# A change to a kernel

A Trainium2 kernel in raw Bass. Each change is traced through the code before it is run; then its result is given, and at the end why.

## The inputs

The reference program's inputs, by name, type and shape:

~~~text
x: float32 [32, 64, 256]
ctx_2048: float32 [32, 64, 256]
mask_BxS2_ik0: int32 [32, 64]
L0_xattn_q_w: float32 [256, 256]
L0_xattn_q_b: float32 [256]
L0_xattn_kv_w: float32 [256, 512]
L0_xattn_kv_b: float32 [512]
L0_xattn_out_w: float32 [256, 256]
L0_xattn_out_b: float32 [256]
L0_xattn_postnorm_w: float32 [256]
L0_xattn_mlp_w1: float32 [256, 1024]
L0_xattn_mlp_b1: float32 [1024]
L0_xattn_mlp_w2: float32 [1024, 256]
L0_xattn_mlp_b2: float32 [256]
L1_xattn_ln1_w: float32 [256]
L1_xattn_ln1_b: float32 [256]
L1_xattn_ln2_w: float32 [256]
L1_xattn_ln2_b: float32 [256]
L1_xattn_maa_x: float32 [256]
L1_xattn_maa_w: float32 [256]
L1_xattn_maa_k: float32 [256]
L1_xattn_maa_v: float32 [256]
L1_xattn_maa_r: float32 [256]
L1_xattn_maa_g: float32 [256]
L1_xattn_maa_w1: float32 [256, 160]
L1_xattn_maa_w2: float32 [5, 32, 256]
L1_xattn_time_decay: float32 [256]
L1_xattn_decay_w1: float32 [256, 64]
L1_xattn_decay_w2: float32 [64, 256]
L1_xattn_faaaa: float32 [32, 8, 1]
L1_xattn_Wr: float32 [256, 256]
L1_xattn_Wk: float32 [256, 256]
L1_xattn_Wv: float32 [256, 256]
L1_xattn_Wg: float32 [256, 256]
L1_xattn_Wo: float32 [256, 256]
L1_xattn_gn_w: float32 [256]
L1_xattn_gn_b: float32 [256]
L1_xattn_fmaa_k: float32 [256]
L1_xattn_fmaa_r: float32 [256]
L1_xattn_fWk: float32 [256, 256]
L1_xattn_fWr: float32 [256, 256]
L1_xattn_fWv: float32 [256, 256]
~~~

## The kernel

This version passes the check below. Parts that the changes do not touch are left out, as marked.

~~~python
from contextlib import ExitStack
import numpy as np
import concourse.bass as bass
from concourse import mybir
B, L, C = 32, 64, 256
KEYS = 2 * L
NH0, DH = 16, 16
NH1, S = 32, 8
F = 4 * C
MAA = 5
DM, DD = 32, 64
P = 128
H = C // P
GB = 4
T = GB * L
TT = T // P
GROUPS = B // GB
R = 4
NS = (GB // 2) * R
FC = F // P
EPS0, EPS1 = 1e-6, 1e-5
MASKED = -1e30
BANK_USES = [
# ... lines 24 to 32 left out
BANK_OF = {use: (b, k, len(uses)) for b, uses in enumerate(BANK_USES) for k, use in enumerate(uses)}
MIX_ORDER = (2, 1, 3, 0, 4)
SETUP = 7
def build(nc, io):
    f32, f32r = mybir.dt.float32, mybir.dt.float32r
    bf16, i32 = mybir.dt.bfloat16, mybir.dt.int32
    ALU, ACT, AX = mybir.AluOpType, mybir.ActivationFunctionType, mybir.AxisListType
    mult, add, sub, amax = ALU.mult, ALU.add, ALU.subtract, ALU.max
    with ExitStack() as ctx:
        def sb(name, shape, dt=f32):
            return ctx.enter_context(nc.sbuf_tensor(name, shape, dt))
        def seqs_of_halves(t):
            return t[:, :, :].rearrange("p h (b l) -> p h b l", l=L)
        def sem(name):
            return ctx.enter_context(nc.semaphore(name))
# ... lines 48 to 85 left out
        v_z = sb("v_z", [P, GB, H * R, 4, DH])
        nmax = sb("nmax", [P, NS, 4])
        den = sb("den", [P, NS, 4])
        rden = sb("rden", [P, NS, 4])
        prob = sb("prob", [P, 4, 4, KEYS])
        prob_T = sb("prob_T", [P, GB // 2, R, 4, P])
# ... lines 92 to 117 left out
        NR = 3
        state = sb("state", [P, NR, H * T])
        rs = sb("rs", [P, NR, H * T])
# ... lines 121 to 128 left out
        bank = [ctx.enter_context(nc.psum_tensor(f"bank{b}", [P, 512], f32)) for b in range(8)]
        bank_full = [sem(f"bank_full{b}") for b in range(8)]
        bank_free = [sem(f"bank_free{b}") for b in range(8)]
        def psum(use):
            return bank[BANK_OF[use][0]]
        def first(g):
            return isinstance(g, int) and g == 0
        def full(eng, use, g):
            b, k, n = BANK_OF[use]
            eng.wait_ge(bank_full[b], g * n + (k + 1))
        def room(eng, use, g):
            b, k, n = BANK_OF[use]
            if not first(g) or k:
                eng.wait_ge(bank_free[b], g * n + k)
        def taken(eng, use, g):
            b, k, n = BANK_OF[use]
            eng.wait_ge(bank_free[b], g * n + (k + 1))
        def filled(ins, use):
            ins.then_inc(bank_full[BANK_OF[use][0]], 1)
        def freed(ins, use):
            ins.then_inc(bank_free[BANK_OF[use][0]], 1)
# ... lines 150 to 163 left out
        s0_done, state_done, rs_done = sem("s0_done"), sem("state_done"), sem("rs_done")
# ... lines 165 to 167 left out
        def seqs(ap):
            return ap.rearrange("p (a l) -> p a l", l=L)
# ... lines 170 to 172 left out
        SMALL = [(b1, "b1"), (rows, "rows"), (cols, "cols"), (parity, "parity")]
# ... lines 174 to 180 left out
            def load_h(g):
                if not first(g):
                    full(sp, "v1", g - 1)
                sp.dma_start(h_T[:, :, :, :], io["h_T"][bass.ds(g, 1), :, :].rearrange(
                    "g p (h b k) -> p (g h) b k", h=H, b=GB)).then_inc(h_in, 16)
            def load_mask(g):
                if not first(g):
                    sp.wait_ge(mask_done, g)
                sp.dma_start(mask_i[:, :, :], io["mask"][:, bass.ds(g * GB, GB), :].broadcast_to([P, GB, L])).then_inc(mask_in, 16)
            def load_x(g):
                if not first(g):
                    taken(sp, "out", g - 1)
                sp.dma_start(x_tok[:, :, :], io["x"][bass.ds(g * T, T), :].rearrange(
                    "(t p) c -> p t c", p=P)).then_inc(x_in, 16)
            def store(g):
                sp.wait_ge(o_done, g + 1)
                sp.dma_start(io["out"][bass.ds(g * T, T), :].rearrange("(t p) c -> p t c", p=P),
                             o[:, :, :]).then_inc(out_done, 16)
# ... lines 199 to 217 left out
        def _(pe):
            mm = nc.tensor.matmul
            def project_T(use, w, x, g):
                room(pe, use, g)
                for m in range(H):
                    for k in range(H):
                        last = mm(psum(use)[:, m * T:(m + 1) * T], w[:, k, m * P:(m + 1) * P], x[:, k, :],
                                  start=k == 0, stop=k == H - 1)
                filled(last, use)
            def project_tok(use, x, w, g):
                room(pe, use, g)
                for t in range(TT):
                    for k in range(H):
                        last = mm(psum(use)[:, t * C:(t + 1) * C], x[:, k, t * P:(t + 1) * P], w[:, k, :],
                                  start=k == 0, stop=k == H - 1)
                filled(last, use)
            def turn(use, x, g):
                room(pe, use, g)
                for t in range(TT):
                    for h in range(H):
                        last = nc.tensor.transpose(psum(use)[:, h * T + t * P:h * T + (t + 1) * P],
                                                   x[:, t, h * P:(h + 1) * P], ident[:, :])
                filled(last, use)
            def q_proj(g):
                pe.wait_ge(h_in, g * 16 + 16)
                room(pe, "q", g)
                for m in range(H):
                    for k in range(H):
                        last = mm(psum("q")[:, m * T:(m + 1) * T], q_w[:, k, m * P:(m + 1) * P],
                                  h_T[:, k, :, L:KEYS], start=k == 0, stop=k == H - 1)
                filled(last, "q")
            def k_proj(m, g):
                room(pe, f"k{m}", g)
                for k in range(H):
                    last = mm(psum(f"k{m}")[:, :], k_w[:, k, m * P:(m + 1) * P], h_T[:, k, :, :],
                              start=k == 0, stop=k == H - 1)
                filled(last, f"k{m}")
            def v_proj(n, g):
                room(pe, f"v{n}", g)
                for j in range(2):
                    for k in range(H):
                        last = mm(psum(f"v{n}")[:, j * C:(j + 1) * C], h_T[:, k, 2 * n + j, :], v_w[:, k, :],
                                  start=k == 0, stop=k == H - 1)
                filled(last, f"v{n}")
            def scores(n, g):
                bp, r = n // R, n % R
                if n == 0:
                    taken(pe, "q", g)
                    taken(pe, "k0", g)
                    taken(pe, "k1", g)
                    pe.wait_ge(mask_done, g + 1)
                room(pe, f"s{n}", g)
                out = psum(f"s{n}")
                for j in range(4):
                    b, h = 2 * bp + j // 2, j % 2
                    mm(out[:, j * P:(j + 1) * P], q_T[32 * r:32 * r + 32, h, b, :, :],
                       k_T[32 * r:32 * r + 32, h, b, :], start=j == 0, stop=False, skip_group_check=True)
                filled(mm(out[:, :], ones[32 * r:32 * r + 1, :], mask[32 * r:32 * r + 1, 2 * bp:2 * bp + 2, :]
                          .unsqueeze(2).broadcast_to([1, 2, H, KEYS]), start=False, stop=True,
                          skip_group_check=True), f"s{n}")
            def turn_probs(n, g):
                pe.wait_ge(prob_done, g * NS + n + 1)
                room(pe, f"p{n}", g)
                for j in range(4):
                    last = nc.tensor.transpose(psum(f"p{n}")[:, j * P:(j + 1) * P], prob[:, n % 4, j, :], ident[:, :])
                filled(last, f"p{n}")
            def attend(bp, g):
                taken(pe, f"p{R * bp + 2}", g)
                taken(pe, f"p{R * bp + 3}", g)
                if bp:
                    taken(pe, "v1", g)
                room(pe, f"o{bp}", g)
                for j in range(4):
                    b, h = 2 * bp + j // 2, j % 2
                    c = h * P + (j // 2) * L
                    for par in range(2):
                        for r in range(R):
                            last = mm(psum(f"o{bp}")[32 * r:32 * r + 32, c:c + L],
                                      v_z[:, b, h * R + r, 2 * par:2 * par + 2, :],
                                      prob_T[:, bp, r, j, par * L:(par + 1) * L], start=par == 0, stop=par == 1)
                filled(last, f"o{bp}")
            def out_proj(g):
                taken(pe, "o1", g)
                project_tok("out", att_T, out_w, g)
            def turn_norm(g):
                pe.wait_ge(nrm_done, g + 1)
                turn("norm", nrm, g)
            def mlp_up(n, g):
                if n == 0:
                    taken(pe, "norm", g)
                room(pe, f"m{n}", g)
                for j in range(2):
                    c = (2 * n + j) * P
                    for k in range(H):
                        last = mm(psum(f"m{n}")[:, j * T:(j + 1) * T], w1[:, k, c:c + P], n_T[:, k, :],
                                  start=k == 0, stop=k == H - 1)
                filled(last, f"m{n}")
            def mlp_down(t, g):
                if t == 0:
                    room(pe, "mlp", g)
                for k in range(FC):
                    if t == 0 and k % 2 == 0:
                        taken(pe, f"m{k // 2}", g)
                    last = mm(psum("mlp")[:, t * C:(t + 1) * C], hid[:, k, t * P:(t + 1) * P], w2[:, k, :],
                              start=k == 0, stop=k == FC - 1)
                if t == TT - 1:
                    filled(last, "mlp")
            def turn_xa(g):
                pe.wait_ge(xh_done[0], g + 1)
                turn("xa", xh, g)
            def maa(g):
                pe.wait_ge(xx_done, g + 1)
                room(pe, "maa", g)
                for k in range(H):
                    mm(psum("maa")[:, 0:T], maa_w1[:, k, 0:P], xx[:, k, :], start=k == 0, stop=k == H - 1)
                for k in range(H):
                    last = mm(psum("maa")[0:DM, T:2 * T], maa_w1[:, k, P:P + DM], xx[:, k, :],
                              start=k == 0, stop=k == H - 1)
                filled(last, "maa")
            def mix(f, g):
                if f == MIX_ORDER[0]:
                    taken(pe, "maa", g)
                room(pe, f"mix{f}", g)
                for h in range(H):
                    if f < 4:
                        w, x = maa_w2[32 * f:32 * f + 32, h * P:(h + 1) * P], th[32 * f:32 * f + 32, :]
                    else:
                        w, x = maa_w2g[:, h * P:(h + 1) * P], thg[:, :]
                    last = mm(psum(f"mix{f}")[:, h * T:(h + 1) * T], w, x, start=True, stop=True)
                filled(last, f"mix{f}")
            def decay1(g):
                pe.wait_ge(mixed_done, g * MAA + MIX_ORDER.index(0) + 1)
                room(pe, "decay1", g)
                for k in range(H):
                    last = mm(psum("decay1")[0:DD, 0:T], decay_w1[:, k, :], mixed[:, 0, k, :],
                              start=k == 0, stop=k == H - 1)
                filled(last, "decay1")
            def decay2(g):
                taken(pe, "decay1", g)
                room(pe, "decay2", g)
                for h in range(H):
                    last = mm(psum("decay2")[:, h * T:(h + 1) * T], decay_w2[:, h * P:(h + 1) * P], d1[:, :],
                              start=True, stop=True)
                filled(last, "decay2")
            def proj(use, f, w, g):
                pe.wait_ge(mixed_done, g * MAA + MIX_ORDER.index(f) + 1)
                project_T(use, w, mixed[:, f, :, :], g)
            def v_centred(g):
                taken(pe, "v", g)
                room(pe, "vc", g)
                mm(psum("vc")[:, :], centre[:, :], v_hi[:, :], start=True, stop=False)
                filled(mm(psum("vc")[:, :], centre[:, :], v_lo[:, :], start=False, stop=True), "vc")
            def bonus_sum(g):
                pe.wait_ge(ruk_done, g + 1)
                room(pe, "bonus", g)
                filled(mm(psum("bonus")[:, :], block[:, :], ruk[:, :, :], start=True, stop=True), "bonus")
            def v_rep(t, g):
                room(pe, f"vr{t}", g)
                mm(psum(f"vr{t}")[:, :], rep[:, t, :], v_hi[:, :], start=True, stop=False)
                filled(mm(psum(f"vr{t}")[:, :], rep[:, t, :], v_lo[:, :], start=False, stop=True), f"vr{t}")
            def y_sum(t, g):
                pe.wait_ge(rs_done, g * S + t + 1)
                if t == 0:
                    room(pe, "y", g)
                last = mm(psum("y")[:, :], fold[:, t, :], rs[:, t % NR, :], start=t == 0, stop=t == S - 1)
                if t == S - 1:
                    filled(last, "y")
            def variance(g):
                pe.wait_ge(sq_done, g + 1)
                room(pe, "var", g)
                n = P // S
                for t in range(TT):
                    for h in range(H):
                        c = (t * H + h) * n
                        last = mm(psum("var")[:, c:c + n], sq[:, h, t * P:(t + 1) * P], mean16[:, :],
                                  start=True, stop=True)
                filled(last, "var")
            def turn_rstd(g):
                pe.wait_ge(gwide_done, g + 1)
                room(pe, "rstd", g)
                for t in range(TT):
                    for h in range(H):
                        last = nc.tensor.transpose(psum("rstd")[:, h * T + t * P:h * T + (t + 1) * P],
                                                   g_wide[:, t, h * P:(h + 1) * P], ident[:, :])
                filled(last, "rstd")
            def w_out(g):
                pe.wait_ge(z_done, g + 1)
                project_tok("wo", z, wo, g)
            def turn_xc(g):
                pe.wait_ge(xh_done[1], g + 1)
                turn("xc", xh2, g)
            def ffn_key(g):
                pe.wait_ge(xkr_done, g + 1)
                project_T("fk", fwk, xk2, g)
            def ffn_value(g):
                pe.wait_ge(kk_done, g + 1)
                project_tok("fv", kk, fwv, g)
            def both(g0, g1, g2):
                a, b, c = (g is not None for g in (g0, g1, g2))
                if a: q_proj(g0); k_proj(0, g0); v_proj(0, g0); k_proj(1, g0)
                if b: turn_xa(g1)
                if a: v_proj(1, g0)
                if b: maa(g1)
                for n in range(NS + 3):
                    if a and n < NS: scores(n, g0)
                    if c and n == 0: w_out(g2)
                    if b and n == 3: proj("k", 1, wk, g1)
                    if b and n == 4: proj("r", 3, wr, g1)
                    if b and n < MAA: mix(MIX_ORDER[n], g1)
                    if b and n == 2: proj("v", 2, wv, g1)
                    if c and n == 2: turn_xc(g2)
                    if b and n == 5: decay1(g1)
                    if c and n == 5: ffn_key(g2)
                    if a and n >= 3: turn_probs(n - 3, g0)
                    if b and n == 6: decay2(g1); proj("g", 4, wg, g1)
                    if c and n == 6: project_tok("fr", xr2, fwr, g2)
                    if b and n == 7: v_centred(g1)
                    if c and n == 7: ffn_value(g2)
                    if a and n == R + 3: attend(0, g0)
                    if b and n == 8: bonus_sum(g1); v_rep(0, g1)
                    if b and n == 9: v_rep(1, g1); v_rep(2, g1)
                    if b and n == 10: y_sum(0, g1); v_rep(3, g1)
                if a: attend(1, g0)
                if b: y_sum(1, g1); v_rep(4, g1)
                if a: out_proj(g0)
                for t in range(2, S):
                    if b:
                        y_sum(t, g1)
                        if t + 3 < S: v_rep(t + 3, g1)
                    if a and t == 3: turn_norm(g0)
                    if a and 4 <= t < 7: mlp_up(t - 4, g0)
                    if a and t == 6: mlp_up(3, g0)
                if a: mlp_down(0, g0)
                if b: variance(g1)
                if a: mlp_down(1, g0)
                if b: turn_rstd(g1)
            pe.wait_ge(l0_w, 16 * (len(L0_LOADS) + len(L0_LATER)))
            pe.wait_ge(setup, SETUP)
            both(0, None, None)
            pe.wait_ge(l1_w, 16 * len(L1_LOADS))
            pe.wait_ge(l1_const, 2)
            both(1, 0, None)
            with pe.Fori(2, GROUPS) as i:
                both(i, i - 1, i - 2)
            both(None, GROUPS - 1, GROUPS - 2)
            both(None, None, GROUPS - 1)
        @blk.scalar
        def _(act):
            fn = nc.scalar.activation
            def q_out(g):
                full(act, "q", g)
                for h in range(H):
                    for par in range(2):
                        last = fn(q_T[:, h, :, par, :], seqs(psum("q")[:, h * T:(h + 1) * T]), ACT.Identity,
                                  bias=q_bias[:, h, par:par + 1], scale=parity[:, par:par + 1])
                freed(last, "q")
            def k_out(m, g):
                full(act, f"k{m}", g)
                freed(fn(k_T[:, m, :, :], psum(f"k{m}")[:, :].rearrange("p (b k) -> p b k", b=GB),
                         ACT.Identity, bias=cols[:, KB, m:m + 1]), f"k{m}")
            def exps(n, g):
                act.wait_ge(nmax_done, g * NS + n + 1)
                for j in range(4):
                    last = fn(prob[:, n % 4, j, :], psum(f"s{n}")[:, j * P:(j + 1) * P], ACT.Exp,
                              bias=nmax[:, n, j:j + 1], accum_out=den[:, n, j:j + 1])
                freed(last, f"s{n}")
            def probs_T(n, g):
                if n == 0 and not first(g):
                    full(act, "mlp", g - 1)
                full(act, f"p{n}", g)
                freed(fn(prob_T[:, n // R, n % R, :, :], psum(f"p{n}")[:, :].rearrange("p (j q) -> p j q", j=4),
                         ACT.Copy), f"p{n}")
            def squares(g):
                taken(act, "out", g)
                for t in range(TT):
                    last = fn(nrm[:, t, :], res[:, t, :], ACT.Square, accum_out=ss[:, t:t + 1])
                last.then_inc(ss_done, 1)
            def norm_T(g):
                full(act, "norm", g)
                for h in range(H):
                    last = fn(n_T[:, h, :], psum("norm")[:, h * T:(h + 1) * T], ACT.Identity,
                              scale=cols[:, POST, h:h + 1])
                freed(last, "norm")
            def gelu(n, g):
                full(act, f"m{n}", g)
                for j in range(2):
                    c = 2 * n + j
                    last = fn(hid[:, c, :], psum(f"m{n}")[:, j * T:(j + 1) * T], ACT.Gelu_apprx_tanh,
                              bias=b1[:, c:c + 1])
                freed(last, f"m{n}")
            def maa_tanh(g):
                full(act, "maa", g)
                fn(th[:, :], psum("maa")[:, 0:T], ACT.Tanh)
                freed(fn(thg[:, :], psum("maa")[0:DM, T:2 * T], ACT.Tanh), "maa")
            def decay_tanh(g):
                full(act, "decay1", g)
                freed(fn(d1[:, :], psum("decay1")[0:DD, 0:T], ACT.Tanh), "decay1")
            def decays(g):
                full(act, "decay2", g)
                for h in range(H):
                    last = fn(ew[:, h, :, :], seqs(psum("decay2")[:, h * T:(h + 1) * T]), ACT.Exp,
                              bias=cols[:, TD, h:h + 1])
                freed(last, "decay2")
                taken(act, "decay2", g)
                fn(w_sh[:, :, :, 1:L].rearrange("p h b l -> p (h b) l"),
                   ew[:, :, :, 0:L - 1].rearrange("p h b l -> p (h b) l"), ACT.Exp, scale=-1.0).then_inc(w_done, 1)
            def keep(use, dst, g):
                full(act, use, g)
                freed(fn(dst, psum(use)[:, :], ACT.Copy), use)
            def v_high(g):
                full(act, "v", g)
                fn(v_hi[:, :], psum("v")[:, :], ACT.Copy).then_inc(vhi_done, 1)
            def gate_tanh(g):
                full(act, "g", g)
                act.wait_ge(w_done, g + 1)
                fn(gate[:, :, :], psum("g")[:, :], ACT.Tanh, scale=0.5).then_inc(tg_done, 1)
            def y_square(g):
                taken(act, "y", g)
                fn(sq[:, :, :], yc[:, :, :], ACT.Square).then_inc(sq_done, 1)
            def relu_square(g):
                full(act, "fk", g)
                freed(fn(kk[:, :, :], psum("fk")[:, :], ACT.Relu), "fk")
                taken(act, "fk", g)
                fn(kk[:, :, :], kk[:, :, :], ACT.Square).then_inc(kk_done, 1)
            def recept_tanh(g):
                full(act, "fr", g)
                freed(fn(tr[:, :, :], psum("fr")[:, :], ACT.Tanh, scale=0.5), "fr")
            def both(g0, g1, g2):
                a, b, c = (g is not None for g in (g0, g1, g2))
                if a: q_out(g0); k_out(0, g0); k_out(1, g0)
                if b: maa_tanh(g1)
                for n in range(NS + 3):
                    if a and n < NS: exps(n, g0)
                    if b and n == 2: v_high(g1)
                    if b and n == 3: keep("k", k1[:, :, :, :], g1)
                    if b and n == 4: keep("r", r1[:, :, :, :], g1)
                    if b and n == 5: decay_tanh(g1)
                    if c and n == 5: relu_square(g2)
                    if b and n == 6: decays(g1); gate_tanh(g1)
                    if c and n == 6: recept_tanh(g2)
                    if b and n == 7: keep("vc", v_c[:, :], g1)
                    if a and n >= 3 and n % 2: probs_T(n - 3, g0)
                if a: squares(g0); norm_T(g0)
                if a:
                    for n in range(FC // 2): gelu(n, g0)
                if b: y_square(g1)
            for dst, name in SMALL:
                act.dma_start(dst[:], io[name]).then_inc(small_w, 16)
            for dst, name in L1_LOADS:
                act.dma_start(dst[:], io[name]).then_inc(l1_w, 16)
            act.wait_ge(small_w, 16 * len(SMALL))
            act.wait_ge(setup, SETUP)
            both(0, None, None)
            both(1, 0, None)
            with act.Fori(2, GROUPS) as i:
                both(i, i - 1, i - 2)
            both(None, GROUPS - 1, GROUPS - 2)
            both(None, None, GROUPS - 1)
        @blk.gpsimd
        def _(pool):
            tt = nc.gpsimd.tensor_tensor
            def residuals(g, par):
                pool.wait_ge(x_in, g * 16 + 16)
                if not (isinstance(g, int) and g < 2):
                    taken(pool, "wo", g - 2)
                for dst, row, done in ((x1[:, par, :, :], B2, xb2_done), (x_ob[:, :, :], OB, xob_done)):
                    tt(dst, x_tok[:, :, :], rows[:, row, :].unsqueeze(1).broadcast_to([P, TT, C]),
                       add).then_inc(done, 1)
                    if row == B2:
                        pool.wait_ge(xb2_done, g + 1)
            def normalise(n, g):
                pool.wait_ge(rden_done, g * NS + n + 1)
                p = prob[:, n % 4, :, :]
                tt(p, p, rden[:, n, :].unsqueeze(2).broadcast_to([P, 4, KEYS]), mult).then_inc(prob_done, 1)
            def rms_power(g):
                pool.wait_ge(ssm_done, g + 1)
                tt(rms[:, :], ssm[:, :], power[:, :], ALU.pow).then_inc(rms_done, 1)
            def ln_power(i, g):
                pool.wait_ge(vare_done[i], g + 1)
                tt(rstd[:, i, :], vare[:, i, :], power[:, :], ALU.pow).then_inc(rstd_done[i], 1)
            def first_states(g):
                if not first(g):
                    pool.wait_ge(state_done, g * S)
                nc.gpsimd.tensor_copy(kv[:, :, :, 0], s0[:, bass.ds(g, 1), :, :].rearrange(
                    "p g s a -> p (g s) a")).then_inc(s0_done, 1)
            def add_xa(f, g):
                taken(pool, f"mix{f}", g)
                m = mixed[:, f, :, :].rearrange("p h (b l) -> p (h b) l", l=L)
                tt(m, m, xa[:, :, :, 1:L + 1].rearrange("p h b l -> p (h b) l"), add).then_inc(mixed_done, 1)
            def read_state(t, g):
                if t == 0:
                    taken(pool, "r", g)
                pool.wait_ge(state_done, g * S + t + 1)
                tt(rs[:, t % NR, :], r1[:, :, :, :].rearrange("p h b l -> p (h b l)"), state[:, t % NR, :],
                   mult).then_inc(rs_done, 1)
            def both(g0, g1, g2, par):
                a, b = g0 is not None, g1 is not None
                if b: ln_power(0, g1)
                if g2 is not None: ln_power(1, g2)
                if b: first_states(g1)
                for n in range(NS + 1):
                    if b and n < MAA: add_xa(MIX_ORDER[n], g1)
                    if a and n >= 1: normalise(n - 1, g0)
                    if a and n == 5: residuals(g0, par)
                if b: read_state(0, g1); read_state(1, g1); read_state(2, g1)
                if a: rms_power(g0)
                if b:
                    for t in range(3, S): read_state(t, g1)
            pool.wait_ge(small_w, 16 * len(SMALL))
            pool.wait_ge(setup, SETUP)
            both(0, None, None, 0)
            pool.wait_ge(l1_w, 16 * len(L1_LOADS))
            pool.wait_ge(l1_const, 2)
            both(1, 0, None, 1)
            with pool.Fori(2, GROUPS, 2) as i:
                both(i, i - 1, i - 2, 0)
                both(i + 1, i, i - 1, 1)
            both(None, GROUPS - 1, GROUPS - 2, 0)
            both(None, None, GROUPS - 1, 1)
        @blk.vector
        def _(dve):
            tt, ts, stt = nc.vector.tensor_tensor, nc.vector.tensor_scalar, nc.vector.scalar_tensor_tensor
            def v_out(n, g):
                full(dve, f"v{n}", g)
                for j in range(2):
                    last = tt(v_z[:, 2 * n + j, :, 0:4:3, :],
                              psum(f"v{n}")[:, j * C:(j + 1) * C].rearrange("p (r a d) -> p r a d", a=2, d=DH),
                              rows[:, VB, :].rearrange("p (r a d) -> p r a d", a=2, d=DH), add)
                freed(last, f"v{n}")
            def mask_row(g):
                dve.wait_ge(mask_in, g * 16 + 16)
                full(dve, "v0", g)
                ts(mask[:, :, 0:L], mask_i[:, :, :], 0, MASKED, ALU.is_equal, mult).then_inc(mask_done, 1)
            def row_max(n, g):
                full(dve, f"s{n}", g)
                nc.vector.tensor_reduce(nmax[:, n, :], psum(f"s{n}")[:, :].rearrange("p (j k) -> p j k", j=4),
                                        AX.X, amax, negate=True).then_inc(nmax_done, 1)
            def reciprocals(n, g):
                taken(dve, f"s{n}", g)
                nc.vector.reciprocal(rden[:, n, :], den[:, n, :]).then_inc(rden_done, 1)
            def probs_T(n, g):
                full(dve, f"p{n}", g)
                freed(nc.vector.tensor_copy(prob_T[:, n // R, n % R, :, :],
                                            psum(f"p{n}")[:, :].rearrange("p (j q) -> p j q", j=4)), f"p{n}")
            def att_out(bp, g):
                full(dve, f"o{bp}", g)
                freed(nc.vector.tensor_copy(att_T[:, :, bp * P:(bp + 1) * P],
                                            psum(f"o{bp}")[:, 0:H * P].rearrange("p (h q) -> p h q", h=H)), f"o{bp}")
            def residual(use, dst, x, x_done, g):
                if x_done is not None:
                    dve.wait_ge(x_done, g + 1)
                full(dve, use, g)
                freed(tt(dst, psum(use)[:, :].rearrange("p (t c) -> p t c", t=TT), x, add), use)
            def rms_mean(g):
                dve.wait_ge(ss_done, g + 1)
                ts(ssm[:, :], ss[:, :], 1.0 / C, EPS0, mult, add).then_inc(ssm_done, 1)
            def rms_norm(g):
                dve.wait_ge(rms_done, g + 1)
                taken(dve, "out", g)
                for t in range(TT):
                    last = ts(nrm[:, t, :], res[:, t, :], rms[:, t:t + 1], None, mult)
                last.then_inc(nrm_done, 1)
            def ln_stats(i, x, x_use, g):
                taken(dve, x_use, g)
                for t in range(TT):
                    last = nc.vector.bn_stats(stats[:, i, t, :], x[:, t, :])
                last.then_inc(stat_done[i], 1)
                dve.wait_ge(stat_done[i], g + 1)
                nc.vector.memset(carrier[:, :], 0.0)
                for t in range(TT):
                    last = nc.vector.bn_aggr(mv[:, i, t, :], stats[:, i, t, :])
                last.then_inc(mv_done[i], 1)
                dve.wait_ge(mv_done[i], g + 1)
                ts(vare[:, i, :], mv[:, i, :, 1], EPS1, None, add).then_inc(vare_done[i], 1)
            def ln_norm(i, x, dst, g):
                dve.wait_ge(rstd_done[i], g + 1)
                for t in range(TT):
                    last = ts(dst[:, t, :], x[:, t, :], mv[:, i, t, 0:1], rstd[:, i, t:t + 1], sub, mult)
                last.then_inc(xh_done[i], 1)
            def shifted(i, use, x, d, w, bias, g):
                full(dve, use, g)
                nc.vector.tensor_copy(x[:, :, :, 0].rearrange("p h b -> p (h b)"),
                                      edge[:, bass.ds(g, 1), 1 - i, :].rearrange("p g a -> p (g a)")
                                      ).then_inc(edge_done[i], 1)
                for h in range(H):
                    last = ts(x[:, h, :, 1:L + 1], seqs(psum(use)[:, h * T:(h + 1) * T]), cols[:, w, h:h + 1],
                              cols[:, bias, h:h + 1], mult, add)
                freed(last, use)
                dve.wait_ge(edge_done[i], g + 1)
                taken(dve, use, g)
                tt(d[:, :, :, :].rearrange("p h b l -> p (h b) l"),
                   x[:, :, :, 0:L].rearrange("p h b l -> p (h b) l"),
                   x[:, :, :, 1:L + 1].rearrange("p h b l -> p (h b) l"), sub).then_inc(sx_done[i], 1)
                dve.wait_ge(sx_done[i], g + 1)
            def lerp(dst, x, d, col, h):
                return stt(seqs(dst[:, h, :]), d[:, h, :, :], cols[:, col, h:h + 1], x[:, h, :, 1:L + 1], mult, add)
            def maa_in(g):
                for h in range(H):
                    last = lerp(xx, xa, sx, MAAX, h)
                last.then_inc(xx_done, 1)
            def mix_m(f, g):
                full(dve, f"mix{f}", g)
                for h in range(H):
                    last = stt(mixed[:, f, h, :], psum(f"mix{f}")[:, h * T:(h + 1) * T], cols[:, MAA0 + f, h:h + 1],
                               sx[:, h, :, :].rearrange("p b l -> p (b l)"), add, mult)
                freed(last, f"mix{f}")
            def v_low(g):
                dve.wait_ge(vhi_done, g + 1)
                freed(tt(v_lo[:, :], psum("v")[:, :], v_hi[:, :].bitcast(f32), sub), "v")
            def gate_out(g):
                dve.wait_ge(tg_done, g + 1)
                freed(stt(gate[:, :, :].rearrange("p h t -> p (h t)"), gate[:, :, :].rearrange("p h t -> p (h t)"),
                          1.0, psum("g")[:, :], add, mult), "g")
            def r_u_k(g):
                taken(dve, "r", g)
                for h in range(H):
                    last = stt(ruk[:, h, :], k1[:, h, :, :].rearrange("p b l -> p (b l)"), cols[:, U, h:h + 1],
                               r1[:, h, :, :].rearrange("p b l -> p (b l)"), mult, mult)
                last.then_inc(ruk_done, 1)
            def bonus_out(g):
                taken(dve, "vc", g)
                full(dve, "bonus", g)
                freed(tt(bonus[:, :], psum("bonus")[:, :], v_c[:, :], mult), "bonus")
            def scan(t, g):
                full(dve, f"vr{t}", g)
                if t == 0:
                    dve.wait_ge(w_done, g + 1)
                    dve.wait_ge(s0_done, g + 1)
                freed(tt(kv[:, t, :, 1:L], k1[:, :, :, 0:L - 1].rearrange("p h b l -> p (h b) l"),
                         psum(f"vr{t}")[:, :].rearrange("p (a l) -> p a l", l=L)[:, :, 0:L - 1], mult), f"vr{t}")
                if not first(g) or t >= NR:
                    dve.wait_ge(rs_done, g * S + (t - NR + 1 if t >= NR else 0))
                taken(dve, f"vr{t}", g)
                nc.vector.tensor_tensor_scan(state[:, t % NR, :], w_sh[:, :, :, :].rearrange("p h b l -> p (h b l)"),
                                             kv[:, t, :, :].rearrange("p a l -> p (a l)"), 0.0, mult,
                                             add).then_inc(state_done, 1)
            def y_out(g):
                full(dve, "y", g)
                taken(dve, "bonus", g)
                freed(tt(yc[:, :, :].rearrange("p h t -> p (h t)"), psum("y")[:, :], bonus[:, :], add), "y")
            def var_out(g):
                full(dve, "var", g)
                freed(ts(gv[:, :], psum("var")[:, 0:TT * NH1], EPS1, None, add), "var")
            def widen(g):
                taken(dve, "var", g)
                ts(g_rstd[:, :].bitcast(i32), gv[:, :].bitcast(i32), -0.5, float(0x5f3759df), mult,
                   add).then_inc(newton_done, 1)
                for n in range(3):
                    k = g * 10 + 3 * n
                    dve.wait_ge(newton_done, k + 1)
                    tt(g_t[:, :], g_rstd[:, :], g_rstd[:, :], mult).then_inc(newton_done, 1)
                    dve.wait_ge(newton_done, k + 2)
                    stt(g_t[:, :], g_t[:, :], -0.5, gv[:, :], mult, mult).then_inc(newton_done, 1)
                    dve.wait_ge(newton_done, k + 3)
                    stt(g_rstd[:, :], g_t[:, :], 1.5, g_rstd[:, :], add, mult).then_inc(newton_done, 1)
                dve.wait_ge(newton_done, g * 10 + 10)
                nc.vector.tensor_copy(g_wide[:, :, :].rearrange("p t (n s) -> p (t n) s", s=S),
                                      g_rstd[:, :].unsqueeze(2).broadcast_to([P, TT * NH1, S])
                                      ).then_inc(gwide_done, 1)
            def group_norm(g):
                full(dve, "rstd", g)
                freed(tt(z[:, :, :].rearrange("p h t -> p (h t)"), psum("rstd")[:, :],
                         yc[:, :, :].rearrange("p h t -> p (h t)"), mult), "rstd")
                taken(dve, "rstd", g)
                for h in range(H):
                    last = ts(z[:, h, :], z[:, h, :], gn_half[:, 0, h:h + 1], gn_half[:, 1, h:h + 1], mult, add)
                last.then_inc(z2_done, 1)
                dve.wait_ge(z2_done, g + 1)
                taken(dve, "g", g)
                tt(z[:, :, :], z[:, :, :], gate[:, :, :], mult).then_inc(z_done, 1)
            def ffn_in(g):
                for dst, col in ((xk2, FMK), (xr2, FMR)):
                    for h in range(H):
                        last = lerp(dst, xc, sc, col, h)
                last.then_inc(xkr_done, 1)
            def out(g):
                full(dve, "fv", g)
                taken(dve, "fr", g)
                freed(stt(tr[:, :, :].rearrange("p t c -> p (t c)"), tr[:, :, :].rearrange("p t c -> p (t c)"), 1.0,
                          psum("fv")[:, :], add, mult), "fv")
                if not first(g):
                    dve.wait_ge(out_done, g * 16)
                taken(dve, "fv", g)
                stt(o[:, :, :], tr[:, :, :], 0.5, x2[:, :, :], mult, add).then_inc(o_done, 1)
            def both(g0, g1, g2, par):
                a, b, c = (g is not None for g in (g0, g1, g2))
                if b:
                    ln_norm(0, x1[:, 1 - par, :, :], xh, g1)
                    shifted(0, "xa", xa, sx, LN1W, LN1B, g1)
                    maa_in(g1)
                if a: mask_row(g0); v_out(0, g0); v_out(1, g0)
                for n in range(NS + 3):
                    if a and n < NS: row_max(n, g0)
                    if b and n == 3: v_low(g1)
                    if b and n < MAA: mix_m(MIX_ORDER[n], g1)
                    if c and n == 0:
                        if not first(g2):
                            dve.wait_ge(o_done, g2)
                        residual("wo", x2[:, :, :], x1[:, par, :, :], None, g2)
                        ln_stats(1, x2, "wo", g2)
                    if c and n == 1: ln_norm(1, x2, xh2, g2)
                    if c and n == 3:
                        shifted(1, "xc", xc, sc, LN2W, LN2B, g2)
                        ffn_in(g2)
                    if a and 1 <= n <= NS: reciprocals(n - 1, g0)
                    if b and n == 6: r_u_k(g1)
                    if b and n == 7: gate_out(g1)
                    if a and n == 8: att_out(0, g0)
                    if a and n >= 3 and n % 2 == 0: probs_T(n - 3, g0)
                    if c and n == 8: out(g2)
                    if b and n == 8: bonus_out(g1)
                    if b and n == 9: scan(0, g1); scan(1, g1)
                if b: scan(2, g1)
                if a: att_out(1, g0)
                if b: scan(3, g1)
                if a: residual("out", res, x_ob[:, :, :], xob_done, g0)
                if b: scan(4, g1)
                if a: rms_mean(g0)
                if b: scan(5, g1)
                if a: rms_norm(g0)
                if b:
                    for t in range(6, S): scan(t, g1)
                    y_out(g1)
                    var_out(g1)
                    widen(g1)
                if a: residual("mlp", x1[:, par, :, :], x1[:, par, :, :], xb2_done, g0)
                if b: group_norm(g1)
                if a: ln_stats(0, x1[:, par, :, :], "mlp", g0)
            nc.vector.memset(w_sh[:, :, :, 0], 0.0).then_inc(setup, 1)
            nc.vector.memset(v_z[:, :, :, :, :], 0.0).then_inc(setup, 1)
            nc.vector.memset(mask[:, :, L:KEYS], 0.0).then_inc(setup, 1)
            nc.vector.memset(ones[:, :], 1.0).then_inc(setup, 1)
            nc.vector.memset(power[:, :], -0.5).then_inc(setup, 1)
            dve.wait_ge(small_w, 16 * len(SMALL))
            ts(gn_half[:, :, :], cols[:, GNW:GNB + 1, :], 0.5, None, mult).then_inc(setup, 1)
            for par in range(2):
                last = ts(q_bias[:, :, par], cols[:, QB, :], parity[:, par:par + 1], None, mult)
            last.then_inc(setup, 1)
            dve.wait_ge(setup, SETUP)
            both(0, None, None, 0)
            dve.wait_ge(l1_w, 16 * len(L1_LOADS))
            nc.vector.tensor_copy(rep[:, :, :], kv[:, 0:2, :, :].rearrange("p s a l -> p (s a l)")
                                  .rearrange("p (t m) -> p t m", t=S)).then_inc(l1_const, 1)
            nc.vector.tensor_copy(centre[:, :], kv[:, 2, 0:2, :].rearrange("p a l -> p (a l)")).then_inc(l1_const, 1)
            both(1, 0, None, 1)
            with dve.Fori(2, GROUPS, 2) as i:
                both(i, i - 1, i - 2, 0)
                both(i + 1, i, i - 1, 1)
            both(None, GROUPS - 1, GROUPS - 2, 0)
            both(None, None, GROUPS - 1, 1)
def shape_constants():
    p = np.arange(P)
    same = (p[:, None] // S == p[None, :] // S).astype(np.float32)
    at = (p[None, :] % S == np.arange(S)[:, None]).astype(np.float32)
    return {
        "ident": np.eye(P, dtype=np.float32),
        "block": same,
        "centre": np.eye(P, dtype=np.float32) - same / S,
        "mean16": np.ascontiguousarray((p[:, None] // S == np.arange(P // S)[None, :]).astype(np.float32) / S),
        "rep": np.ascontiguousarray((same[:, None, :] * at.T[:, :, None]).astype(np.float32)),
        "fold": np.ascontiguousarray((same[:, None, :] * (at[None, :, :] - 1 / S)).astype(np.float32)),
        "parity": np.stack([(p // DH % 2 == i).astype(np.float32) / DH for i in range(2)], axis=1),
    }
def kernel(**inputs):
    import concourse.bacc as bacc
    from concourse.bass_utils import run_bass_kernel_spmd
    a = {k: np.asarray(v) for k, v in inputs.items()}
    l0 = {k[len("L0_xattn_"):]: v for k, v in a.items() if k.startswith("L0_xattn_")}
    l1 = {k[len("L1_xattn_"):]: v for k, v in a.items() if k.startswith("L1_xattn_")}
    def rows_of(w):
        return np.ascontiguousarray(w.reshape(-1, P, w.shape[1]).transpose(1, 0, 2))
    def half_cols(v):
        return np.ascontiguousarray(v.reshape(-1, H, P).transpose(2, 0, 1))
    x, ctx = a["x"], a["ctx_2048"]
    h = np.concatenate([ctx, x], axis=1)
    h_T = h.reshape(GROUPS, GB, KEYS, H, P).transpose(0, 4, 3, 1, 2)
    vectors = [l0["q_b"], l0["kv_b"][0::2], l0["postnorm_w"], l1["ln1_w"], l1["ln1_b"], l1["ln2_w"], l1["ln2_b"],
               l1["maa_x"], l1["maa_w"], l1["maa_k"], l1["maa_v"], l1["maa_r"], l1["maa_g"], l1["time_decay"],
               l1["faaaa"].reshape(C), l1["gn_w"], l1["gn_b"], l1["fmaa_k"], l1["fmaa_r"]]
    s0 = ctx[:, 2:2 + S, :].reshape(GROUPS, GB, H, P, S).transpose(3, 0, 4, 2, 1)
    edge = ctx[:, 0:2, :].reshape(GROUPS, GB, 2, H, P).transpose(4, 0, 2, 3, 1)
    arrays = {
        "x": np.ascontiguousarray(x.reshape(B * L, C)),
        "h_T": np.ascontiguousarray(h_T).reshape(GROUPS, P, H * GB * KEYS),
        "q_w": rows_of(l0["q_w"]), "k_w": rows_of(l0["kv_w"][:, 0::2]), "v_w": rows_of(l0["kv_w"][:, 1::2]),
        "out_w": rows_of(l0["out_w"]), "w1": rows_of(l0["mlp_w1"]), "w2": rows_of(l0["mlp_w2"]),
        "b1": np.ascontiguousarray(l0["mlp_b1"].reshape(FC, P).T),
        "rows": np.ascontiguousarray(np.broadcast_to(
            np.stack([l0["kv_b"][1::2], l0["out_b"], l0["mlp_b2"]])[None], (P, 3, C))),
        "cols": half_cols(np.stack(vectors)),
        "mask": np.ascontiguousarray(a["mask_BxS2_ik0"]).reshape(1, B, L),
        "maa_w1": rows_of(l1["maa_w1"]),
        "maa_w2": np.ascontiguousarray(l1["maa_w2"][0:4].reshape(P, C)),
        "maa_w2g": np.ascontiguousarray(l1["maa_w2"][4]),
        "decay_w1": rows_of(l1["decay_w1"]), "decay_w2": l1["decay_w2"],
        "wr": rows_of(l1["Wr"].T), "wk": rows_of(l1["Wk"].T), "wv": rows_of(l1["Wv"].T), "wg": rows_of(l1["Wg"].T),
        "wo": rows_of(l1["Wo"].T), "fwk": rows_of(l1["fWk"].T), "fwr": rows_of(l1["fWr"].T),
        "fwv": rows_of(l1["fWv"].T),
        "s0": np.ascontiguousarray(s0).reshape(P, GROUPS, S, H * GB),
        "edge": np.ascontiguousarray(edge).reshape(P, GROUPS, 2, H * GB),
        **shape_constants(),
    }
    nc = bacc.Bacc("TRN2", target_bir_lowering=False, num_devices=1)
    io = {n: nc.dram_tensor(f"in_{n}", v.shape, mybir.dt.from_np(v.dtype), kind="ExternalInput").ap()
          for n, v in arrays.items()}
    io["out"] = nc.dram_tensor("out", (B * L, C), mybir.dt.float32, kind="ExternalOutput").ap()
    build(nc, io)
    r = run_bass_kernel_spmd(nc, [{f"in_{n}": v for n, v in arrays.items()}], core_ids=[0])
    return r.results[0]["out"].reshape(B, L, C)
~~~

## The check

Each version is built for the chip and then run in the instruction-level simulator with its race detector on. The run must end, and the outputs must be finite and agree with the reference within bounds. A version can fail by a data race, a semaphore race, a deadlock, NaN or inf, wrong values, a read of memory that it has not written, or a refusal by the build. The simulator fills memory that was never written with NaN and refuses most reads of bytes that still belong to an earlier tile.

## Change 1, to the kernel above

~~~diff
--- before.py
+++ after.py
@@ -416,16 +416,16 @@
                 a, b, c = (g is not None for g in (g0, g1, g2))
                 if a: q_proj(g0); k_proj(0, g0); v_proj(0, g0); k_proj(1, g0)
                 if b: turn_xa(g1)
-                if a: v_proj(1, g0)
+                if a: v_proj(1, g0); scores(0, g0)
                 if b: maa(g1)
                 for n in range(NS + 3):
-                    if a and n < NS: scores(n, g0)
+                    if a and 1 <= n < NS: scores(n, g0)
                     if c and n == 0: w_out(g2)
                     if b and n == 3: proj("k", 1, wk, g1)
                     if b and n == 4: proj("r", 3, wr, g1)
                     if b and n < MAA: mix(MIX_ORDER[n], g1)
+                    if c and n == 2: turn_xc(g2)
                     if b and n == 2: proj("v", 2, wv, g1)
-                    if c and n == 2: turn_xc(g2)
                     if b and n == 5: decay1(g1)
                     if c and n == 5: ffn_key(g2)
                     if a and n >= 3: turn_probs(n - 3, g0)
@@ -436,10 +436,10 @@
                     if a and n == R + 3: attend(0, g0)
                     if b and n == 8: bonus_sum(g1); v_rep(0, g1)
                     if b and n == 9: v_rep(1, g1); v_rep(2, g1)
-                    if b and n == 10: y_sum(0, g1); v_rep(3, g1)
                 if a: attend(1, g0)
+                if b: y_sum(0, g1); v_rep(3, g1)
+                if a: out_proj(g0)
                 if b: y_sum(1, g1); v_rep(4, g1)
-                if a: out_proj(g0)
                 for t in range(2, S):
                     if b:
                         y_sum(t, g1)
@@ -619,10 +619,11 @@
                     if b and n < MAA: add_xa(MIX_ORDER[n], g1)
                     if a and n >= 1: normalise(n - 1, g0)
                     if a and n == 5: residuals(g0, par)
-                if b: read_state(0, g1); read_state(1, g1); read_state(2, g1)
+                if b:
+                    for t in range(4): read_state(t, g1)
                 if a: rms_power(g0)
                 if b:
-                    for t in range(3, S): read_state(t, g1)
+                    for t in range(4, S): read_state(t, g1)
             pool.wait_ge(small_w, 16 * len(SMALL))
             pool.wait_ge(setup, SETUP)
             both(0, None, None, 0)
@@ -790,22 +791,24 @@
                     for h in range(H):
                         last = lerp(dst, xc, sc, col, h)
                 last.then_inc(xkr_done, 1)
-            def out(g):
+            def value_gated(g):
                 full(dve, "fv", g)
                 taken(dve, "fr", g)
                 freed(stt(tr[:, :, :].rearrange("p t c -> p (t c)"), tr[:, :, :].rearrange("p t c -> p (t c)"), 1.0,
                           psum("fv")[:, :], add, mult), "fv")
+            def out(g):
                 if not first(g):
                     dve.wait_ge(out_done, g * 16)
                 taken(dve, "fv", g)
                 stt(o[:, :, :], tr[:, :, :], 0.5, x2[:, :, :], mult, add).then_inc(o_done, 1)
             def both(g0, g1, g2, par):
                 a, b, c = (g is not None for g in (g0, g1, g2))
+                if a: mask_row(g0)
                 if b:
                     ln_norm(0, x1[:, 1 - par, :, :], xh, g1)
                     shifted(0, "xa", xa, sx, LN1W, LN1B, g1)
                     maa_in(g1)
-                if a: mask_row(g0); v_out(0, g0); v_out(1, g0)
+                if a: v_out(0, g0); v_out(1, g0)
                 for n in range(NS + 3):
                     if a and n < NS: row_max(n, g0)
                     if b and n == 3: v_low(g1)
@@ -824,12 +827,12 @@
                     if b and n == 7: gate_out(g1)
                     if a and n == 8: att_out(0, g0)
                     if a and n >= 3 and n % 2 == 0: probs_T(n - 3, g0)
-                    if c and n == 8: out(g2)
+                    if c and n == 8: value_gated(g2)
                     if b and n == 8: bonus_out(g1)
-                    if b and n == 9: scan(0, g1); scan(1, g1)
-                if b: scan(2, g1)
+                    if b and n == 9: scan(0, g1)
+                if b: scan(1, g1)
                 if a: att_out(1, g0)
-                if b: scan(3, g1)
+                if b: scan(2, g1); scan(3, g1)
                 if a: residual("out", res, x_ob[:, :, :], xob_done, g0)
                 if b: scan(4, g1)
                 if a: rms_mean(g0)
@@ -837,6 +840,8 @@
                 if a: rms_norm(g0)
                 if b:
                     for t in range(6, S): scan(t, g1)
+                if c: out(g2)
+                if b:
                     y_out(g1)
                     var_out(g1)
                     widen(g1)
~~~

### Trace

1. The diff, in order.
 - PE `both`: `scores(0, g0)` moves ahead of `maa(g1)`. It touches the banks of s0 and maa, q_T, k_T and mask.
 - PE n==2: `turn_xc(g2)` moves ahead of `proj("v", ...)`. It touches the banks of xc and v.
 - PE tail: `y_sum(0)`/`v_rep(3)` move behind `attend(1)`, and `out_proj` moves ahead of `y_sum(1)`/`v_rep(4)`. It touches the banks of y, vr3, vr4, o1 and out, and the rs slots.
 - Pool: `read_state(3)` moves ahead of `rms_power`. It touches rs slot 0 and state slot 0.
 - DVE: `out` is split into `value_gated` (n==8) and `out` (after `scan(7)`). It touches tr, x2, o, `o_done` and bank fv.
 - DVE: `mask_row` moves to the top. It touches mask, `mask_in`, `mask_done` and `full v0`.
 - DVE: `scan(1)` moves out of n==9, and `scan(2)` moves behind `att_out(1)`.

2. Early `scores(0)`: is there a cycle? It waits `taken q`, `k0`, `k1` and `mask_done >= g+1`. ACT starts with `q_out`, `k_out(0)`, `k_out(1)`, ahead of `maa_tanh`, so the three taken waits do not depend on maa. DVE `mask_row(g0)` is now its first act and waits `mask_in` and v0, which PE fills before `turn_xa`. PE then needs `xh_done[0]` for `turn_xa`; DVE gives it in `ln_norm(0)` after `mask_row`. `shifted` waits xa, already filled by PE, and `maa_in` waits nothing from maa. If s0 follows v0 or v1 in its bank, `v_out` runs after `maa_in` and never needs PE's maa. For i=2: mask_done reaches 3, scores(0,2) goes, then maa(1). Closed by `if a: mask_row(g0)` at the top of DVE `both`.

3. Does the mask overwrite bytes still being read? The readers are scores(n, g-1). `mask_row` keeps `full(dve, "v0", g)`; v_proj(0,g) comes after all scores of g-1 on PE, and the Trainium skill (TensorE page) says matmuls start and complete in program order. Closed by that wait.

4. Can SP starve the earlier `mask_row`? The SP sequence is left out. Its printed waits are v1 of g-1, mask_done, `taken out` of g-1 and o_done. What moved behind `mask_row(i)` on DVE is `ln_norm(0)`, `shifted(0)` and `maa_in`, none of which increments any of these. `load_mask(i)` waits mask_done >= i, given by iteration i-1. No new SP cycle follows.

5. Bank order. `room` waits `g*n + k`, so two uses sharing a bank must keep their PE order. BANK_USES is left out, but the old order bounds what can share. When stages mix, a use of group g needs every use of g-1 in that bank freed.
 - v and xc: the old order ran v(i-1) before xc(i-2), while v(i-1) would need xc(i-2) freed. That would have blocked the passing code, so they are in different banks.
 - y and o1: o1(i) would need y(i-1) freed, but y fills at t=7, after attend(1). Not shared.
 - vr3 and o1: o1 would need scan(3), which sat behind `att_out(1)`, which waits o1. Not shared.
 - vr4 and out: out would need scan(4), which sat behind `residual("out")`. Not shared.
 - maa and s0: sharing was possible in the old order, and would now block. No printed line settles it.

6. `turn_xc` before `proj v`: it waits `xh_done[1]`, from DVE n==1 `ln_norm(1)`. That needs rstd_done[1] from Pool `ln_power(1)`, which needs vare_done[1] from n==0 after w_out. PE passed w_out and the n==1 mix and scores, so DVE reaches it without v. `v_low` is at DVE n==3 and waits ACT n==2; both are after it. No cycle.

7. Tail order. Trip by trip:
 - DVE n==9 scan(0) needs vr0 (PE n==8). n==10 `probs_T(7)` needs PE turn_probs(7) at n==10.
 - PE before that issued v_rep(1) and v_rep(2) at n==9. If vr2 needed scan(1) (vr1 and vr2 in one bank), scan(1), now behind `probs_T(7)`, would close a cycle. With vr over two or more banks in turn, vr2 needs at most vr0, freed by scan(0). BANK_USES is unseen here too.
 - scan(1) then needs only vr1. attend(1) needs p6 (ACT n==9) and p7 (DVE n==10). `att_out(1)` follows.
 - PE y_sum(0) waits rs_done g*8+1: read_state(0) after scan(0). v_rep(3) follows, then out_proj after att_out(1).
 - DVE scan(2); scan(3) needs vr3, issued before out_proj, and rs_done g*8+1. `residual("out")` follows.
 - PE y_sum(1) needs scan(1); v_rep(4) feeds scan(4), which waits rs_done g*8+2. All of these are behind nothing blocked.

8. Pool: `read_state(3)` waits state_done g*8+4, from scan(3), which precedes `rms_mean`. `rms_power` then waits ssm_done, and `rms_norm` waits rms_done after scan(5), which needs rs_done g*8+3. Those reads are already done. PE t=3: y_sum(3) has its read, and turn_norm waits `rms_norm`. Last trip: read_state(7) needs scan(7) after `rms_norm`. No cycle.

9. rs slot 0: can `read_state(3)` overwrite it while y_sum(0) reads? `read_state` has no direct wait on PE. Chain: read_state(3) waits scan(3), scan(3) waits `full vr3`, and PE issues v_rep(3) after y_sum(0). The new line `y_sum(0, g1); v_rep(3, g1)` keeps this pair, as do `y_sum(1)`; `v_rep(4)` and the loop's t with t+3. Slot 1 at t=4 and slot 2 at t=5 follow likewise. State slot 0 at scan(3) waits rs_done g*8+1. Ordered.

10. `out` late. tr is rewritten in place by `value_gated`, whose increment is on fv; `out` waits `taken fv`, so that read is ordered. x2 is next written by `residual("wo")`, behind `wait_ge(o_done, g2)`, so it follows out(g2-1). tr is next written, as `xh2`, by DVE `ln_norm(1)` at n==1, behind the same o_done wait, and then by ACT `recept_tanh`: it waits fr, PE's fr comes after ffn_key, that waits xkr_done, which DVE raises after the o_done wait. Ordered. o waits `out_done`, the prior store.

11. Does the later o_done starve SP? If `load_x(i)` came after `store(i-2)`, `residual("out")`, now ahead of `out`, would hang on xob_done. The old DVE n==8 ran `probs_T(5)` before `out`; that needs normalise(5), behind Pool's `residuals(i)`, behind x_in. So the passing SP order has load_x(i) before store(i-2). For later loads (`load_h(i+1)`, `load_x(i+1)`), nothing in DVE's iteration i waits. Closed.

12. Ends of the run: `both(None, None, GROUPS-1)` runs `value_gated` at n==8 and then `out`; `if c: out(g2)` is outside the `if b`. With g2 None it is skipped, and the two `if b` blocks keep y_out after the scans. Operands and shapes are the old ones, and no engine changed for any instruction.

13. Weighing. No printed line gives a race: the rs chain survives, tr and x2 are covered by o_done, and mask by v0. The riskiest new access is read_state(3) onto rs slot 0, closed by v_rep(3) staying behind y_sum(0). What remains is a hang if the unseen table puts the wrong uses in one bank, for example s0 with maa, or vr1 with vr2. The printed lines give no reason for either, so a pass is forecast.

Verdict before the run: it passes the check (chance of passing: 85 in 100).

### Result

The version passed the check.

## Why change 1 passed

A near version failed with a data race:

~~~text
RaceCondition: Single-core race (core 0)
WRITE(rs) without proper synchronization with prior op READ(rs) which is PE instruction #2237, but this WRITE is only synchronized with PE instructions through #2236.
Prior Instruction I-1351 :  PE Matmult wait:S[bank_free7]>=42 out=[dt.float32@bank7_set:[[512, 128], [1, 512]]] in=[dt.float32@rs_set:[[1536, 128], [1, 512]], dt.float32@fold_set:[[1024, 128], [1, 128]]] start_tensor_calc=True stop_tensor_calc=False tile_size=(128, 128) tile_position=(0, 0) 
[cut]
~~~

From that version to this one:

~~~diff
--- before.py
+++ after.py
@@ -437,9 +437,8 @@
                     if b and n == 8: bonus_sum(g1); v_rep(0, g1)
                     if b and n == 9: v_rep(1, g1); v_rep(2, g1)
-                    if b and n == 10: v_rep(3, g1)
-                if b: y_sum(0, g1); v_rep(4, g1)
                 if a: attend(1, g0)
-                if b: y_sum(1, g1)
+                if b: y_sum(0, g1); v_rep(3, g1)
                 if a: out_proj(g0)
+                if b: y_sum(1, g1); v_rep(4, g1)
                 for t in range(2, S):
                     if b:
@@ -832,7 +831,7 @@
                     if b and n == 8: bonus_out(g1)
                     if b and n == 9: scan(0, g1)
-                if b: scan(1, g1); scan(2, g1)
+                if b: scan(1, g1)
                 if a: att_out(1, g0)
-                if b: scan(3, g1)
+                if b: scan(2, g1); scan(3, g1)
                 if a: residual("out", res, x_ob[:, :, :], xob_done, g0)
                 if b: scan(4, g1)
~~~

The easiest place to break is the reuse of `rs`, which has `NR = 3` slots. `read_state(3)` writes slot 0, which `y_sum(0)` reads, and Pool has no direct wait on PE. The order comes through `read_state(3)` waiting on `state_done` for `scan(3)`, and `scan(3)` on `full(dve, f"vr{t}", g)`. That fill covers `y_sum(0)` only if PE issues it later. The deciding rule, from the code, is therefore that `v_rep(t + 3)` must follow `y_sum(t)` wherever no other wait orders the two. The Trainium skill's TensorE page adds that matmuls start and complete in program order.

The line that keeps this is `if b: y_sum(0, g1); v_rep(3, g1)`, with `y_sum(1, g1); v_rep(4, g1)` after `out_proj`. The original kernel was protected by the same pairs at other places.

The near version put `v_rep(3, g1)` at n == 10, ahead of `y_sum(0, g1)`. Its message names a READ of `rs` by PE #2237 with `start_tensor_calc=True stop_tensor_calc=False`; among reads of `rs`, only t = 0 has that start flag. The WRITE was ordered through #2236 only, likely the last matmul of `v_rep(3)`; the write is likely `read_state(3)`. By the code, this bites only where `g0` is None, in `both(None, GROUPS - 1, GROUPS - 2)`: with `g0`, `att_out(1)` holds `scan(3)` back until PE has done `attend(1)`, which stood after `y_sum(0)`, and `residual("out", ...)` holds `scan(4)` back until `out_proj`, which stood after `y_sum(1)`. In that call `v_rep(4)` before `y_sum(1)` exposed slot 1 in the same way; no run shows that pair.

The trace in hindsight. The forecast was right. Step 9 decided it: it followed `read_state(3)` back to `v_rep(3)` standing behind `y_sum(0)`, exactly the pair that the near version broke. Steps 5 and 7 left two doubts on the omitted BANK_USES: s0 with maa, and vr1 with vr2. Either sharing would have closed a wait cycle, so the pass settles that neither pair shares a bank. Step 4 worked without the omitted SP sequence, and step 11 inferred part of its order from the old kernel; the run ended, which agrees with both. The pass settles nothing about the chip.

To carry over. When a reorder moves the matmuls that read a rotating buffer, check that the instruction whose completion leads to the slot's next write (here `v_rep(t + 3)`) is still issued after the slot's read (`y_sum(t)`).
